# A change to a kernel

A Trainium2 kernel in Tile for eight cores. Each change is traced through the code before it is run; then its result is given, and at the end why.

## The inputs

From the reference program:

~~~python
kernel_name = 'mk_recurrent_d1_jaxref_r8_3e0b0f'
~~~

The reference program's inputs, by name, type and shape, before any split over the cores:

~~~text
L0_attn_x: bfloat16 [8, 512, 128]
L0_attn_Wq: bfloat16 [128, 128]
L0_attn_Wk: bfloat16 [128, 128]
L0_attn_Wv: bfloat16 [128, 128]
L0_attn_Wo: bfloat16 [128, 128]
L0_attn_compressibility: bfloat16 [16, 1, 1]
L0_attn_phase_threshold: bfloat16 [16, 1, 1]
L0_ffn_norm1_w: bfloat16 [128]
L0_ffn_norm2_w: bfloat16 [128]
L0_ffn_wq: bfloat16 [128, 128]
L0_ffn_wk: bfloat16 [128, 128]
L0_ffn_wv: bfloat16 [128, 128]
L0_ffn_wo: bfloat16 [128, 128]
L0_ffn_router_w: bfloat16 [128, 8]
L0_ffn_sh_gate: bfloat16 [128, 256]
L0_ffn_sh_up: bfloat16 [128, 256]
L0_ffn_sh_down: bfloat16 [256, 128]
L0_ffn_e_gate: bfloat16 [8, 128, 256]
L0_ffn_e_up: bfloat16 [8, 128, 256]
L0_ffn_e_down: bfloat16 [8, 256, 128]
~~~

## The kernel

This version passes the check below.

~~~python
import numpy as np
import ml_dtypes
import concourse.bass as bass
import concourse.tile as tile
from concourse import mybir
F32 = mybir.dt.float32
BF = mybir.dt.bfloat16
F16 = mybir.dt.float16
AF = mybir.ActivationFunctionType
OP = mybir.AluOpType
AX = mybir.AxisListType
RSQ8 = 8.0**-0.5
def input_shard_spec():
    return {"L0_attn_x": (("core_a", "core_b", "hbm"), None, None)}
def _consts():
    p = np.arange(128)
    ident = np.eye(128, dtype=np.float32)
    causal = (p[:, None] <= p[None, :]).astype(np.float32)
    rep = (p % 32) // 8
    maskB = np.stack([rep == 2, rep == 1, np.where(p % 32 // 2 == 12, -1.0, 0.0)], axis=1).astype(np.float32)
    maskA = (((p[:, None] % 32) // 16 == np.arange(2)[None, :]) & (p[:, None] % 16 < 8)).astype(np.float32)
    oneA = (((p[:, None] % 32) // 16 == np.arange(2)[None, :]) & (p[:, None] % 16 == 8)).astype(np.float32)
    iota = np.tile(np.arange(8, dtype=np.float32)[None, :], (128, 1))
    selA = np.zeros((16, 4, 128), np.float32)
    for g in range(2):
        for pp in range(128):
            i, b, r = pp // 32, (pp % 32) // 16, pp % 16
            h = 4 * i + 2 * g + b
            if r < 8:
                selA[h, 2 * g, pp] = 1.0
            elif r == 8:
                selA[h, 2 * g + 1, pp] = 1.0
    f32 = np.concatenate([maskB, maskA, oneA, iota, ident], axis=1).astype(np.float32)
    selE = np.zeros((8, 8, 128), np.float32)
    for e in range(8):
        selE[e, e, :] = 1.0
    bf = np.concatenate([ident, causal, causal], axis=1)
    b16 = ml_dtypes.bfloat16
    return f32, selA.reshape(16, 512), bf.astype(b16), selE.reshape(8, 1024).astype(b16)
def kernel(tc, ins, outs):
    nc = tc.nc
    out = outs[0]
    cf_np, sA_np, cb_np, sE_np = _consts()
    cf_d = nc.inline_tensor(cf_np, name="consts_f")
    sA_d = nc.inline_tensor(sA_np, name="consts_sa")
    cb_d = nc.inline_tensor(cb_np, name="consts_b")
    sE_d = nc.inline_tensor(sE_np, name="consts_se")
    I = {k[3:]: v[tuple(slice(None) for _ in v.shape)] for k, v in ins.items()}
    with (
        tc.sbuf_pool(name="cst", bufs=1) as cst,
        tc.sbuf_pool(name="wrk", bufs=2) as wrk,
        tc.psum_pool(name="pss", bufs=3) as pss,
        tc.psum_pool(name="psa", bufs=1) as psa,
    ):
        def sb(name, shape, dt=F32):
            return cst.tile(list(shape), dt, name=name)
        def ps2(dt=F32):
            return pss.tile([128, 2, 512 if dt == F32 else 1024], dt, tag="s", name="s")
        def bankof(tag, shape=(128, 512), dt=F32):
            return psa.tile(list(shape), dt, tag=tag, name=tag)
        x = sb("x", [128, 4, 128], BF)
        nc.sync.dma_start(out=x[:], in_=I["attn_x"][0].rearrange("(p t) d -> p t d", t=4))
        cb = sb("cb", cb_np.shape, BF)
        nc.scalar.dma_start(out=cb[:], in_=cb_d[:, :])
        wA = sb("wA", [128, 4, 128], BF)
        small = sb("small", [128, 4], BF)
        nc.scalar.dma_start(out=small[0:16, 2:3], in_=I["attn_compressibility"].rearrange("h a b -> h (a b)"))
        nc.sync.dma_start(out=wA[:, 0, :], in_=I["attn_Wq"][:, :])
        nc.scalar.dma_start(out=small[0:16, 3:4], in_=I["attn_phase_threshold"].rearrange("h a b -> h (a b)"))
        nc.sync.dma_start(out=wA[:, 1, :], in_=I["attn_Wk"][:, :])
        nc.scalar.preload_act_table_set("natural_log_exp_and_others")
        selA = sb("selA", [16, 512])
        nc.sync.dma_start(out=selA[:], in_=sA_d[:, :])
        cf = sb("cf", cf_np.shape)
        nc.sync.dma_start(out=cf[:], in_=cf_d[:, :])
        wB = sb("wB", [128, 4, 128], BF)
        nc.gpsimd.dma_start(out=wA[:, 2, :], in_=I["attn_Wv"][:, :])
        nc.gpsimd.dma_start(out=wB[:, 0, :], in_=I["ffn_wq"][:, :])
        nc.sync.dma_start(out=wB[:, 1, :], in_=I["ffn_wk"][:, :])
        nc.sync.dma_start(out=small[:, 0:1], in_=I["ffn_norm1_w"].unsqueeze(1))
        nc.sync.dma_start(out=wB[:, 2, :], in_=I["ffn_wv"][:, :])
        nc.sync.dma_start(out=wA[:, 3, :], in_=I["attn_Wo"][:, :])
        nc.sync.dma_start(out=wB[:, 3, :], in_=I["ffn_wo"][:, :])
        nc.sync.dma_start(out=small[:, 1:2], in_=I["ffn_norm2_w"].unsqueeze(1))
        rw = sb("rw", [128, 8], BF)
        nc.sync.dma_start(out=rw[:], in_=I["ffn_router_w"][:, :])
        selE = sb("selE", [8, 1024], BF)
        nc.sync.dma_start(out=selE[:], in_=sE_d[:, :])
        gw = sb("gw", [128, 9, 256], BF)
        uw = sb("uw", [128, 9, 256], BF)
        dw = sb("dw", [128, 9, 2, 128], BF)
        nc.sync.dma_start(out=gw[:, 8, :], in_=I["ffn_sh_gate"][:, :])
        nc.sync.dma_start(out=uw[:, 8, :], in_=I["ffn_sh_up"][:, :])
        nc.sync.dma_start(out=dw[:, 8], in_=I["ffn_sh_down"].rearrange("(f p) d -> p f d", p=128))
        for h in range(2):
            es = slice(4 * h, 4 * h + 4)
            nc.sync.dma_start(out=gw[:, es, :], in_=I["ffn_e_gate"][es].rearrange("e d f -> d e f"))
            nc.sync.dma_start(out=uw[:, es, :], in_=I["ffn_e_up"][es].rearrange("e d f -> d e f"))
            nc.sync.dma_start(
                out=dw[:, es].rearrange("p e f d -> p (e f) d"),
                in_=I["ffn_e_down"][es].rearrange("e (f p) d -> p (e f) d", p=128),
            )
        maskB, oneB, maskA, oneA, iota = cf[:, 0:2], cf[:, 2:3], cf[:, 3:5], cf[:, 5:7], cf[:, 7:15]
        identf = cf[:, 15:143]
        identb, causal = cb[:, 0:128], cb[:, 128:384]
        mhalf = sb("mhalf", [128, 2])
        nc.gpsimd.memset(mhalf[:], -0.5)
        wqA = sb("wqA", [128, 2, 128], BF)
        wkA = sb("wkA", [128, 2, 128], BF)
        nc.gpsimd.memset(wqA[:].bitcast(F32), 0.0)
        nc.gpsimd.memset(wkA[:].bitcast(F32), 0.0)
        vA = sb("vA", [128, 16, 2, 96], BF)
        vB = sb("vB", [128, 16, 2, 96], F16)
        for v in (vA, vB):
            nc.gpsimd.memset(v[:, :, :, 16:48].bitcast(F32), 0.0)
            for mh in range(2):
                nc.gpsimd.memset(v[:, :, mh, :].rearrange("p a (m c) -> p a m c", c=48)[:, :, :, 8:16], 1.0)
        st = sb("st", [128, 4, 6])
        mv = sb("mv", [128, 4, 2])
        for t in range(4):
            nc.vector.bn_stats(st[:, t, :], x[:, t, :])
        for t in range(4):
            nc.vector.bn_aggr(mv[:, t, :], st[:, t, :])
        vv = sb("vv", [128, 2, 4])
        nc.vector.tensor_scalar(vv[:, 0, :], mv[:, :, 1], 1e-5, None, op0=OP.add)
        nc.vector.tensor_scalar(vv[:, 1, :], mv[:, :, 1], 1.0 + 1e-6, 1e-11, op0=OP.mult, op1=OP.add)
        lv = sb("lv", [128, 2, 4])
        nc.scalar.activation(lv[:], vv[:], AF.Ln)
        rr = sb("rr", [128, 2, 4])
        nc.scalar.activation(rr[:], lv[:], AF.Exp, scale=-0.5)
        rA, rB = rr[:, 0, :], rr[:, 1, :]
        xn = sb("xn", [128, 4, 128], BF)
        hn = sb("hn", [128, 4, 128])
        xn32 = sb("xn32", [128, 4, 128])
        for t in range(4):
            nc.vector.tensor_scalar(xn[:, t, :], x[:, t, :], mv[:, t, 0:1], rA[:, t : t + 1], op0=OP.subtract, op1=OP.mult)
        sv = sb("sv", [16, 8])
        nc.scalar.activation(sv[:, 0:1], small[0:16, 2:3], AF.Abs)
        nc.scalar.activation(sv[:, 1:2], sv[:, 0:1], AF.Exp, scale=-1.0)
        nc.scalar.activation(sv[:, 2:3], sv[:, 1:2], AF.Ln, bias=1.0)
        nc.vector.tensor_scalar(sv[:, 3:4], small[0:16, 2:3], 0.0, 1e-6, op0=OP.max, op1=OP.add)
        nc.vector.tensor_tensor(sv[:, 4:5], sv[:, 2:3], sv[:, 3:4], op=OP.add)
        nc.vector.reciprocal(sv[:, 5:6], sv[:, 4:5])
        nc.vector.tensor_scalar(sv[:, 6:7], sv[:, 5:6], RSQ8, None, op0=OP.mult)
        nc.vector.scalar_tensor_tensor(sv[:, 7:8], small[0:16, 3:4], -1.0, sv[:, 5:6], op0=OP.mult, op1=OP.mult)
        ptw = ps2(BF)
        for n in range(2):
            nc.tensor.transpose(ptw[:, 0, 128 * n : 128 * n + 128], wA[:, n, :], identb)
        for n, dst in enumerate((wqA, wkA)):
            src = ptw[:, 0, 128 * n : 128 * n + 128].rearrange("p (i g c) -> p g i c", i=4, g=2)
            for g in range(2):
                d = dst[:, g, :].rearrange("p (c s) -> p c s", s=16)[:, :, 0:8]
                nc.scalar.activation(d, src[:, g].rearrange("p i (b d) -> p i b d", b=2), AF.Copy)
        pxt = ps2(BF)
        for t in range(4):
            nc.tensor.transpose(pxt[:, 0, 128 * t : 128 * t + 128], xn[:, t, :], identb)
        xT = sb("xT", [128, 512], BF)
        nc.scalar.activation(xT[:].rearrange("c (p t) -> c t p", t=4), pxt[:, 0, 0:512].rearrange("c (t p) -> c t p", t=4), AF.Copy)
        psc = ps2()
        for g in range(2):
            nc.tensor.matmul(psc[:, 0, 2 * g : 2 * g + 1], lhsT=selA[:, 256 * g : 256 * g + 128], rhs=sv[:, 6:7], start=True, stop=True)
            nc.tensor.matmul(psc[:, 0, 2 * g + 1 : 2 * g + 2], lhsT=selA[:, 256 * g + 128 : 256 * g + 256], rhs=sv[:, 7:8], start=True, stop=True)
        sbA = sb("sbA", [128, 4])
        nc.vector.tensor_copy(sbA[:], psc[:, 0, 0:4])
        nrm = sb("nrm", [128, 2])
        nc.gpsimd.tensor_copy(nrm[:, 0:1], small[:, 0:1])
        for t in range(4):
            nc.gpsimd.tensor_scalar(hn[:, t, :], x[:, t, :], mv[:, t, 0:1], rB[:, t : t + 1], op0=OP.subtract, op1=OP.mult)
        qA = sb("qA", [128, 2, 512], BF)
        kA = sb("kA", [128, 4, 512], BF)
        def projA(g):
            pq = ps2()
            nc.tensor.matmul(pq[:, 0, :], lhsT=wqA[:, g, :], rhs=xT[:], start=True, stop=True)
            nc.tensor.matmul(pq[:, 1, :], lhsT=wkA[:, g, :], rhs=xT[:], start=True, stop=True)
            nc.vector.tensor_scalar(qA[:, g, :], pq[:, 0, :], sbA[:, 2 * g : 2 * g + 1], sbA[:, 2 * g + 1 : 2 * g + 2], op0=OP.mult, op1=OP.add)
            for b in range(2):
                if b == 0 and g == 0:
                    nc.scalar.activation(kA[:, 2 * g + b, :], pq[:, 1, :], AF.Identity, bias=oneA[:, b : b + 1], scale=maskA[:, b : b + 1])
                else:
                    nc.vector.tensor_scalar(kA[:, 2 * g + b, :], pq[:, 1, :], maskA[:, b : b + 1], oneA[:, b : b + 1], op0=OP.mult, op1=OP.add)
        wvo = sb("wvo", [128, 2, 128], BF)
        hT = sb("hT", [128, 512], BF)
        hL = sb("hL", [128, 512], BF)
        wrep = sb("wrep", [128, 2, 4, 4, 4, 8], BF)
        nc.gpsimd.memset(wrep[:].rearrange("p n m i r d -> p (n m i) r d")[:, :, 3, :], 0.0)
        qkB = sb("qkB", [128, 2, 4, 512], BF)
        def wv_prep():
            ptv = ps2(BF)
            for n in range(2):
                nc.tensor.transpose(ptv[:, 0, 128 * n : 128 * n + 128], wA[:, 2 + n, :], identb)
            nc.vector.tensor_copy(wvo[:].rearrange("p n c -> p (n c)"), ptv[:, 0, 0:256])
        def h_prep():
            pht = ps2()
            for t in range(4):
                nc.tensor.transpose(pht[:, 0, 128 * t : 128 * t + 128], hn[:, t, :], identf)
            nc.vector.tensor_scalar(hT[:], pht[:, 0, :], nrm[:, 0:1], None, op0=OP.mult)
            nc.vector.scalar_tensor_tensor(hL[:], pht[:, 0, :], nrm[:, 0:1], hT[:], op0=OP.mult, op1=OP.subtract)
        def wrep_prep(n):
            for m in range(4):
                src = wB[:, n, :].rearrange("p (i m d) -> p m i d", i=4, m=4)[:, m]
                nc.gpsimd.tensor_copy(wrep[:, n, m, :, 0:3, :], src.unsqueeze(2).broadcast_to([128, 4, 3, 8]))
        def vproj(dst, parts, w):
            pv = ps2()
            for t in range(4):
                for n, lhs in enumerate(parts):
                    nc.tensor.matmul(pv[:, 0, 128 * t : 128 * t + 128], lhsT=lhs[:, 128 * t : 128 * t + 128], rhs=w, start=n == 0, stop=n == len(parts) - 1)
            src = pv[:, 0, :].rearrange("p (a h m c) -> p a h m c", a=16, h=2, m=2)
            for mh in range(2):
                d = dst[:, :, mh, :].rearrange("p a (m c) -> p a m c", c=48)[:, :, :, 0:8]
                nc.vector.tensor_copy(d, src[:, :, mh])
        def projB(m):
            pq = ps2()
            for n in range(2):
                w = wrep[:, n, m].rearrange("p i r d -> p (i r d)")
                nc.tensor.matmul(pq[:, n, :], lhsT=w, rhs=hT[:], start=True, stop=False)
                nc.tensor.matmul(pq[:, n, :], lhsT=w, rhs=hL[:], start=False, stop=True)
            hm = wrk.tile([128, 2, 512], BF, tag="hm", name="hm", bufs=2)
            nc.vector.tensor_scalar(hm[:, 0, :], pq[:, 0, :], maskB[:, 0:1], None, op0=OP.mult)
            nc.vector.tensor_scalar(hm[:, 1, :], pq[:, 1, :], maskB[:, 1:2], oneB, op0=OP.mult, op1=OP.add)
            nc.vector.tensor_tensor(qkB[:, :, m, :], pq[:], hm[:], op=OP.subtract)
        acc = {}
        def bank(key, tag):
            if key not in acc:
                acc[key] = bankof(tag)
            return acc[key]
        def vsl(v, kt, i, m):
            return v[:, kt * 4 + i, m // 2, 32 * (m % 2) : 32 * (m % 2) + 32]
        def s_B(hf, m, kp, p):
            ps = ps2()
            for k in range(2):
                kt = 2 * kp + k
                for j in range(2):
                    i = 2 * p + j
                    r = slice(32 * i, 32 * i + 32)
                    nc.tensor.matmul(ps[:, j, 256 * k : 256 * k + 256], lhsT=qkB[r, 1, m, 128 * kt : 128 * kt + 128], rhs=qkB[r, 0, m, 256 * hf : 256 * hf + 256], start=True, stop=True)
            return ps
        def act_B(hf, m, kp, p, ps):
            P = wrk.tile([128, 2, 2, 256], BF, tag="PB", name="PB", bufs=6)
            nc.scalar.activation(P[:].rearrange("p a b c -> p (a b c)"), ps[:].rearrange("p a b -> p (a b)"), AF.Exp, scale=RSQ8)
            return P
        def av_B(hf, m, kp, Ps):
            X = bank(("B", hf), "accB")
            for k in range(2):
                kt = 2 * kp + k
                first, last = (m % 2 == 0 and kt == 0), (m % 2 == 1 and kt == 3)
                for i in range(4):
                    nc.tensor.matmul(X[32 * i : 32 * i + 32, 256 * (m // 2) : 256 * (m // 2) + 256], lhsT=vsl(vB, kt, i, m), rhs=Ps[i // 2][:, i % 2, k, :], start=first, stop=last, skip_group_check=True)
        A_N = (512, 512, 256)
        A_D = (128, 256, 128)
        A_P = (((0, 0, 0, 512),), ((3, 0, 384, 128), (1, 128, 128, 384)), ((2, 0, 256, 256),))
        def s_A(m, p, kind):
            ps = ps2()
            for kt, c, q0, nq in A_P[kind]:
                for j in range(2):
                    i = 2 * p + j
                    r = slice(32 * i, 32 * i + 32)
                    nc.tensor.matmul(ps[:, j, c : c + nq], lhsT=kA[r, m, 128 * kt : 128 * kt + 128], rhs=qA[r, m // 2, q0 : q0 + nq], start=True, stop=True)
            return ps
        def act_A(m, p, kind, ps):
            n = A_N[kind]
            T = wrk.tile([128, 2, 512], F32, tag="T", name="T", bufs=12)
            nc.scalar.activation(T[:, :, 0:n], ps[:, :, 0:n], AF.Sigmoid, scale=2.0)
            return T
        def dve_A(m, p, kind, T):
            n, nd = A_N[kind], A_D[kind]
            P = wrk.tile([128, 2, 512], BF, tag="PA", name="PA", bufs=12)
            nc.vector.scalar_tensor_tensor(P[:, :, 0:n], T[:, :, 0:n], -1.0, T[:, :, 0:n], op0=OP.add, op1=OP.mult)
            mk = causal[:, 0:nd].unsqueeze(1).broadcast_to([128, 2, nd])
            nc.gpsimd.tensor_tensor(P[:, :, 0:nd], P[:, :, 0:nd], mk, op=OP.mult)
            return P
        def av_A(m, p, kind, P):
            X = bank(("A", m // 2), "accA")
            for kt, c, q0, nq in A_P[kind]:
                first = m % 2 == 0 and kt == 0
                last = m % 2 == 1 and kt == 2
                for j in range(2):
                    i = 2 * p + j
                    nc.tensor.matmul(X[32 * i : 32 * i + 32, q0 : q0 + nq], lhsT=vsl(vA, kt, i, m), rhs=P[:, j, c : c + nq], start=first, stop=last, skip_group_check=True)
        ZA = sb("ZA", [128, 16, 32], F16)
        sA = sb("sA", [128, 512])
        def finish_A(mh):
            X = bank(("A", mh), "accA")
            TX = wrk.tile([128, 16, 2, 16], F32, tag="TX", name="TX", bufs=2)
            nc.vector.transpose(TX[:].rearrange("p a b c -> p (a b c)"), X[:])
            rd = wrk.tile([128, 16, 2], F32, tag="rd", name="rd", bufs=2)
            nc.vector.tensor_scalar(rd[:], TX[:, :, :, 8], -2.5e-7, None, op0=OP.add)
            nc.vector.reciprocal(rd[:], rd[:])
            zz = ZA[:].rearrange("p a (h m d) -> p a h m d", h=2, m=2)[:, :, mh]
            nc.vector.tensor_tensor(zz, TX[:, :, :, 0:8], rd[:].unsqueeze(3).broadcast_to([128, 16, 2, 8]), op=OP.mult)
        def post_A():
            ctxA = sb("ctxA", [128, 512], F16)
            nc.vector.transpose(ctxA[:], ZA[:].rearrange("p a b -> p (a b)"))
            cv = ctxA[:].rearrange("c (p t) -> c t p", t=4)
            pa = bankof("accA")
            for t in range(4):
                nc.tensor.matmul(pa[:, 128 * t : 128 * t + 128], lhsT=cv[:, t, :], rhs=wvo[:, 1, :], start=True, stop=True)
            nc.vector.tensor_copy(sA[:], pa[:])
        X2 = sb("X2", [128, 512])
        h2b = sb("h2b", [128, 512], BF)
        xe = sb("xe", [128, 8, 512], BF)
        def chain(hf):
            def w(name, shape, dt=F32):
                return wrk.tile(list(shape), dt, tag=name, name=name, bufs=2)
            hs = slice(256 * hf, 256 * hf + 256)
            cs = [slice(256 * hf + 128 * t, 256 * hf + 128 * t + 128) for t in range(2)]
            ctx, X = w("ctxB", [128, 256], F16), bank(("B", hf), "accB")
            TX = w("TXB", [128, 2, 8, 2, 16])
            nc.vector.transpose(TX[:].rearrange("p h a b c -> p (h a b c)"), X[:])
            rd = w("rdB", [128, 2, 8, 2])
            nc.vector.reciprocal(rd[:], TX[:, :, :, :, 8])
            Z = w("ZB", [128, 8, 32], F16)
            for mh in range(2):
                zz = Z[:].rearrange("p a (h m d) -> p a h m d", h=2, m=2)[:, :, mh]
                nc.vector.tensor_tensor(zz, TX[:, mh, :, :, 0:8], rd[:, mh].unsqueeze(3).broadcast_to([128, 8, 2, 8]), op=OP.mult)
            nc.vector.transpose(ctx[:], Z[:].rearrange("p a b -> p (a b)"))
            yield
            px = bankof("accA")
            for t in range(2):
                nc.tensor.matmul(px[:, 128 * t : 128 * t + 128], lhsT=ctx[:, 128 * t : 128 * t + 128], rhs=wB[:, 3, :], start=True, stop=True)
            nc.vector.tensor_tensor(X2[:, hs], px[:, 0:256], xn32[:].rearrange("p t d -> p (t d)")[:, hs], op=OP.add)
            ms, junk, r2 = w("ms", [128, 2]), w("junk", [128, 256]), w("r2", [128, 2])
            for t in range(2):
                nc.vector.scalar_tensor_tensor(junk[:, 128 * t : 128 * t + 128], X2[:, cs[t]], 1.0 / 128, X2[:, cs[t]], op0=OP.mult, op1=OP.mult, accum_out=ms[:, t : t + 1])
            nc.vector.tensor_scalar(ms[:], ms[:], 1e-6, None, op0=OP.add)
            nc.gpsimd.tensor_tensor(r2[:], ms[:], mhalf[:], op=OP.pow)
            yield
            h2, ph2 = w("h2", [128, 256]), bankof("accA")
            for t in range(2):
                c = slice(128 * t, 128 * t + 128)
                nc.vector.tensor_scalar(h2[:, c], X2[:, cs[t]], r2[:, t : t + 1], None, op0=OP.mult)
                nc.tensor.transpose(ph2[:, c], h2[:, c], identf)
            h2l = w("h2l", [128, 256], BF)
            nc.vector.tensor_scalar(h2b[:, hs], ph2[:, 0:256], nrm[:, 1:2], None, op0=OP.mult)
            nc.vector.scalar_tensor_tensor(h2l[:], ph2[:, 0:256], nrm[:, 1:2], h2b[:, hs], op0=OP.mult, op1=OP.subtract)
            yield
            pl = bankof("accA", (128, 2, 8))
            for t in range(2):
                nc.tensor.matmul(pl[:, t, :], lhsT=h2b[:, cs[t]], rhs=rw[:], start=True, stop=False)
                nc.tensor.matmul(pl[:, t, :], lhsT=h2l[:, 128 * t : 128 * t + 128], rhs=rw[:], start=False, stop=True)
            lg, mx, ix = w("lg", [128, 2, 8]), w("mx", [128, 2, 8]), w("ix", [128, 2, 8], mybir.dt.uint32)
            nc.vector.tensor_copy(lg[:], pl[:])
            for t in range(2):
                nc.vector.max(mx[:, t, :], lg[:, t, :])
            ee, th = w("ee", [128, 2, 8]), w("th", [128, 2, 8])
            nc.vector.tensor_tensor(ee[:], mx[:], mx[:, :, 0:1].broadcast_to([128, 2, 8]), op=OP.subtract)
            nc.scalar.activation(th[:], ee[:], AF.Tanh, scale=0.5)
            for t in range(2):
                nc.vector.max_index(ix[:, t, :], mx[:, t, :], lg[:, t, :])
            ixf = w("ixf", [128, 2, 2])
            nc.vector.tensor_copy(ixf[:], ix[:, :, 0:2])
            oh = w("oh", [128, 2, 2, 8])
            io = iota.unsqueeze(1).broadcast_to([128, 2, 8])
            for k in range(2):
                nc.vector.tensor_tensor(oh[:, k], io, ixf[:, :, k : k + 1].broadcast_to([128, 2, 8]), op=OP.is_equal)
            yield
            om, sm, dd, u = w("om", [128, 2, 8]), w("sm", [128, 2]), w("dd", [128, 2]), w("u", [128, 2])
            nc.vector.tensor_scalar(om[:], th[:], -1.0, 1.0, op0=OP.mult, op1=OP.add)
            nc.vector.reciprocal(om[:], om[:])
            nc.vector.scalar_tensor_tensor(om[:], th[:], 1.0, om[:], op0=OP.add, op1=OP.mult)
            nc.vector.reduce_sum(sm[:], om[:], axis=AX.X)
            nc.vector.reciprocal(sm[:], sm[:])
            nc.vector.scalar_tensor_tensor(dd[:], om[:, :, 1], -1.0, sm[:], op0=OP.add, op1=OP.mult)
            nc.scalar.activation(u[:], dd[:], AF.Tanh, scale=-0.5)
            w12 = w("w12", [128, 2, 2])
            nc.vector.tensor_scalar(w12[:, :, 0], u[:], 0.5, 0.5, op0=OP.mult, op1=OP.add)
            nc.vector.tensor_scalar(w12[:, :, 1], u[:], -0.5, 0.5, op0=OP.mult, op1=OP.add)
            for k in range(2):
                nc.vector.tensor_tensor(oh[:, k], oh[:, k], w12[:, :, k : k + 1].broadcast_to([128, 2, 8]), op=OP.mult)
            cmb = w("cmb", [128, 2, 8], BF)
            nc.vector.tensor_tensor(cmb[:], oh[:, 0], oh[:, 1], op=OP.add)
            yield
            pct, cT = bankof("accA", (128, 1024), BF), w("cT", [8, 256], BF)
            for t in range(2):
                nc.tensor.transpose(pct[0:8, 128 * t : 128 * t + 128], cmb[:, t, :], identb)
            nc.vector.tensor_copy(cT[:], pct[0:8, 0:256])
            for g in range(2):
                yield
                pc = ps2()
                for k in range(4):
                    e = 4 * g + k
                    nc.tensor.matmul(pc[:, k // 2, 256 * (k % 2) : 256 * (k % 2) + 256], lhsT=selE[:, 128 * e : 128 * e + 128], rhs=cT[:], start=True, stop=True)
                pcv = pc[:].rearrange("p a (b n) -> p (a b) n", b=2)
                nc.vector.tensor_tensor(xe[:, 4 * g : 4 * g + 4, hs], pcv, h2b[:, hs].unsqueeze(1).broadcast_to([128, 4, 256]), op=OP.mult)
        units = [("A", m, p, kind) for m in range(4) for kind in range(3) for p in range(2)]
        units += [("B", hf, m, kp, p) for hf in range(2) for m in range(4) for kp in range(2) for p in range(2)]
        n_A = 24
        def a_due(n):
            ready = 12.0 + 0.96 * n + 2.5 * (n > 8) + 2.5 * (n > 14)
            return int(1 + ((ready - 9.5) / 0.76 if ready < 29 else n_A + (ready - 29) / 0.9))
        every = [sb(f"every{h}", [128, 8, 256], BF) for h in range(2)]
        mine = [sb(f"mine{h}", [128, 256], BF) for h in range(2)]
        eorder = [8] + list(range(8))
        xf = x[:].rearrange("p t d -> p (t d)")
        ov = out.rearrange("r (p t) d -> p r t d", t=4)
        with tc.manual_schedule():
            projA(0)
            todo = {}
            def at(step, f, *a):
                todo.setdefault(step, []).append((f, a))
            at(0, wrep_prep, 0)
            at(1, wrep_prep, 1)
            at(1, wv_prep)
            at(3, vproj, vA, (xT,), wvo[:, 0, :])
            at(5, h_prep)
            at(7, projA, 1)
            at(9, projB, 0)
            at(11, vproj, vB, (hT, hL), wB[:, 2, :])
            at(15, projB, 1)
            at(27, projB, 2)
            at(31, projB, 3)
            def pool_misc():
                nc.gpsimd.tensor_copy(nrm[:, 1:2], small[:, 1:2])
                for t in range(4):
                    nc.gpsimd.tensor_scalar(xn32[:, t, :], x[:, t, :], mv[:, t, 0:1], rA[:, t : t + 1], op0=OP.subtract, op1=OP.mult)
            at(26, pool_misc)
            ch = [chain(0), chain(1)]
            def step_chain(hf):
                next(ch[hf], None)
            b1 = n_A + 16
            for k, s in enumerate((0, 3, 6, 8, 10, 12, 13, 14)):
                at(b1 + s + 1, step_chain, 0)
            state = {}
            dq = []
            def s_of(n):
                if n < len(units):
                    u = units[n]
                    state[n] = (s_A if u[0] == "A" else s_B)(*u[1:])
            last_a = max(a_due(n | 1) for n in range(n_A))
            for n in range(n_A):
                due = a_due(n | 1)
                def go(n=n):
                    av_A(*units[n][1:], state.pop(("P", n)))
                    if n == 11:
                        finish_A(0)
                    if n == 23:
                        finish_A(1)
                        post_A()
                at(due, go)
            s_of(0)
            s_of(1)
            for n in range(len(units)):
                s_of(n + 2)
                u = units[n]
                if u[0] == "A":
                    T = act_A(*u[1:], state.pop(n))
                    state["P", n] = dve_A(*u[1:], T)
                else:
                    state["P", n] = act_B(*u[1:], state.pop(n))
                    if u[4]:
                        at(n + 1, av_B, *u[1:4], (state.pop(("P", n - 1)), state.pop(("P", n))))
                for f, a in todo.pop(n, []):
                    f(*a)
            for k in sorted(todo):
                for f, a in todo[k]:
                    f(*a)
            with tc.collective(replica_groups=[list(range(8))], shared_outs=[every[0][:], every[1][:]], sems=2) as cc:
                def down(hf, py, hh, e, first, last):
                    for f in range(2):
                        for tt in range(2):
                            nc.tensor.matmul(py[:, 128 * tt : 128 * tt + 128], lhsT=hh[:, 256 * f + 128 * tt : 256 * f + 128 * tt + 128], rhs=dw[:, e, f, :], start=first and f == 0 and tt == 0, stop=last and f == 1, skip_group_check=True)
                def final(hf, py):
                    hs = slice(256 * hf, 256 * hf + 256)
                    fin = wrk.tile([128, 256], F32, tag="fin", name="fin")
                    nc.vector.tensor_tensor(fin[:], py[:, 0:256], X2[:, hs], op=OP.add)
                    gg = wrk.tile([128, 256], F32, tag="gg", name="gg")
                    nc.scalar.activation(gg[:], fin[:], AF.Silu)
                    nc.vector.tensor_tensor(gg[:], gg[:], sA[:, hs], op=OP.mult)
                    nc.vector.tensor_tensor(mine[hf][:], gg[:], xf[:, hs], op=OP.add)
                    cc.remote_dma_broadcast_einops(every[hf][:], mine[hf][:], remote_sem=cc.sems[hf], repeat="R p f -> S p R f")
                pend = []
                step_chain(1)
                chain_at = {0: 1, 1: 1, 3: 1, 4: 1, 6: 1, 7: 2, 8: 1}
                for k in range(18):
                    hf, n = divmod(k, 9)
                    e = eorder[n]
                    hs = slice(256 * hf, 256 * hf + 256)
                    if n == 0:
                        py = bankof("accB" if hf == 0 else "accA")
                    pr = ps2()
                    pg, pu = pr[:, 0, :], pr[:, 1, :]
                    src = h2b[:, hs] if e == 8 else xe[:, e, hs]
                    for f in range(2):
                        nc.tensor.matmul(pg[:, 256 * f : 256 * f + 256], lhsT=gw[:, e, 128 * f : 128 * f + 128], rhs=h2b[:, hs], start=True, stop=True)
                    for f in range(2):
                        nc.tensor.matmul(pu[:, 256 * f : 256 * f + 256], lhsT=uw[:, e, 128 * f : 128 * f + 128], rhs=src, start=True, stop=True)
                    sg = wrk.tile([128, 512], BF, tag="sg", name="sg", bufs=4)
                    nc.scalar.activation(sg[:], pg, AF.Silu)
                    hh = wrk.tile([128, 512], BF, tag="hh", name="hh", bufs=4)
                    nc.vector.tensor_tensor(hh[:], pu, sg[:], op=OP.mult)
                    pend.append((down, (hf, py, hh, e, n == 0, n == 8)))
                    if n == 8:
                        pend.append((final, (hf, py)))
                    while len(pend) > 2:
                        f_, a_ = pend.pop(0)
                        f_(*a_)
                    for _ in range(chain_at.get(k, 0)):
                        step_chain(1)
                for f_, a_ in pend:
                    f_(*a_)
                for hf in range(2):
                    cc.wait_inc(cc.sems[hf], 16, acquire=[every[hf][:]])
                    for q in range(2):
                        (nc.sync, nc.scalar)[q].dma_start(out=ov[:, 4 * q : 4 * q + 4, 2 * hf : 2 * hf + 2, :], in_=every[hf][:, 4 * q : 4 * q + 4, :].rearrange("p r (t d) -> p r t d", t=2))
~~~

## The check

Each version is built for the chip and then run in the instruction-level simulator with its race detector on. The run must end, and the outputs must be finite and agree with the reference within bounds. A version can fail by a data race, a semaphore race, a deadlock, NaN or inf, wrong values, a read of memory that it has not written, or a refusal by the build. The simulator fills memory that was never written with NaN and refuses most reads of bytes that still belong to an earlier tile. Tile gives a tile its slot at its first write; tiles of one tag take their slots in the order in which the code first writes them, while other ready work may be reordered; a deadlock over slots is found when the kernel is built.

## Change 1, to the kernel above

~~~diff
--- before.py
+++ after.py
@@ -21,22 +21,18 @@
     maskA = (((p[:, None] % 32) // 16 == np.arange(2)[None, :]) & (p[:, None] % 16 < 8)).astype(np.float32)
     oneA = (((p[:, None] % 32) // 16 == np.arange(2)[None, :]) & (p[:, None] % 16 == 8)).astype(np.float32)
     iota = np.tile(np.arange(8, dtype=np.float32)[None, :], (128, 1))
-    selA = np.zeros((16, 4, 128), np.float32)
+    selA = np.zeros((16, 2, 128), np.float32)
     for g in range(2):
         for pp in range(128):
-            i, b, r = pp // 32, (pp % 32) // 16, pp % 16
-            h = 4 * i + 2 * g + b
-            if r < 8:
-                selA[h, 2 * g, pp] = 1.0
-            elif r == 8:
-                selA[h, 2 * g + 1, pp] = 1.0
-    f32 = np.concatenate([maskB, maskA, oneA, iota, ident], axis=1).astype(np.float32)
+            selA[4 * (pp // 32) + 2 * g + (pp % 32) // 16, g, pp] = 1.0
+    rowA = np.stack([p % 16 < 8, p % 16 == 8] * 2, axis=1)
+    f32 = np.concatenate([maskB, maskA, oneA, iota, rowA, ident], axis=1).astype(np.float32)
     selE = np.zeros((8, 8, 128), np.float32)
     for e in range(8):
         selE[e, e, :] = 1.0
     bf = np.concatenate([ident, causal, causal], axis=1)
     b16 = ml_dtypes.bfloat16
-    return f32, selA.reshape(16, 512), bf.astype(b16), selE.reshape(8, 1024).astype(b16)
+    return f32, selA.reshape(16, 256), bf.astype(b16), selE.reshape(8, 1024).astype(b16)
 def kernel(tc, ins, outs):
     nc = tc.nc
     out = outs[0]
@@ -69,7 +65,7 @@
         nc.scalar.dma_start(out=small[0:16, 3:4], in_=I["attn_phase_threshold"].rearrange("h a b -> h (a b)"))
         nc.sync.dma_start(out=wA[:, 1, :], in_=I["attn_Wk"][:, :])
         nc.scalar.preload_act_table_set("natural_log_exp_and_others")
-        selA = sb("selA", [16, 512])
+        selA = sb("selA", [16, 256])
         nc.sync.dma_start(out=selA[:], in_=sA_d[:, :])
         cf = sb("cf", cf_np.shape)
         nc.sync.dma_start(out=cf[:], in_=cf_d[:, :])
@@ -101,7 +97,7 @@
                 in_=I["ffn_e_down"][es].rearrange("e (f p) d -> p (e f) d", p=128),
             )
         maskB, oneB, maskA, oneA, iota = cf[:, 0:2], cf[:, 2:3], cf[:, 3:5], cf[:, 5:7], cf[:, 7:15]
-        identf = cf[:, 15:143]
+        rowA, identf = cf[:, 15:19], cf[:, 19:147]
         identb, causal = cb[:, 0:128], cb[:, 128:384]
         mhalf = sb("mhalf", [128, 2])
         nc.gpsimd.memset(mhalf[:], -0.5)
@@ -151,33 +147,34 @@
             for g in range(2):
                 d = dst[:, g, :].rearrange("p (c s) -> p c s", s=16)[:, :, 0:8]
                 nc.scalar.activation(d, src[:, g].rearrange("p i (b d) -> p i b d", b=2), AF.Copy)
+        psc = bankof("accB")
+        for g in range(2):
+            nc.tensor.matmul(psc[:, 2 * g : 2 * g + 2], lhsT=selA[:, 128 * g : 128 * g + 128], rhs=sv[:, 6:8], start=True, stop=True)
+        sbA = sb("sbA", [128, 4])
+        nc.vector.tensor_tensor(sbA[:], psc[:, 0:4], rowA, op=OP.mult)
         pxt = ps2(BF)
         for t in range(4):
             nc.tensor.transpose(pxt[:, 0, 128 * t : 128 * t + 128], xn[:, t, :], identb)
         xT = sb("xT", [128, 512], BF)
+        nc.scalar.preload_act_table_set("sigmoid_and_others")
         nc.scalar.activation(xT[:].rearrange("c (p t) -> c t p", t=4), pxt[:, 0, 0:512].rearrange("c (t p) -> c t p", t=4), AF.Copy)
-        psc = ps2()
-        for g in range(2):
-            nc.tensor.matmul(psc[:, 0, 2 * g : 2 * g + 1], lhsT=selA[:, 256 * g : 256 * g + 128], rhs=sv[:, 6:7], start=True, stop=True)
-            nc.tensor.matmul(psc[:, 0, 2 * g + 1 : 2 * g + 2], lhsT=selA[:, 256 * g + 128 : 256 * g + 256], rhs=sv[:, 7:8], start=True, stop=True)
-        sbA = sb("sbA", [128, 4])
-        nc.vector.tensor_copy(sbA[:], psc[:, 0, 0:4])
         nrm = sb("nrm", [128, 2])
         nc.gpsimd.tensor_copy(nrm[:, 0:1], small[:, 0:1])
         for t in range(4):
             nc.gpsimd.tensor_scalar(hn[:, t, :], x[:, t, :], mv[:, t, 0:1], rB[:, t : t + 1], op0=OP.subtract, op1=OP.mult)
         qA = sb("qA", [128, 2, 512], BF)
         kA = sb("kA", [128, 4, 512], BF)
-        def projA(g):
-            pq = ps2()
-            nc.tensor.matmul(pq[:, 0, :], lhsT=wqA[:, g, :], rhs=xT[:], start=True, stop=True)
-            nc.tensor.matmul(pq[:, 1, :], lhsT=wkA[:, g, :], rhs=xT[:], start=True, stop=True)
-            nc.vector.tensor_scalar(qA[:, g, :], pq[:, 0, :], sbA[:, 2 * g : 2 * g + 1], sbA[:, 2 * g + 1 : 2 * g + 2], op0=OP.mult, op1=OP.add)
+        def projA(g, tq, tk):
+            pq = bankof(tq)
+            nc.tensor.matmul(pq[:], lhsT=wqA[:, g, :], rhs=xT[:], start=True, stop=True)
+            pk = bankof(tk)
+            nc.tensor.matmul(pk[:], lhsT=wkA[:, g, :], rhs=xT[:], start=True, stop=True)
+            nc.vector.tensor_scalar(qA[:, g, :], pq[:], sbA[:, 2 * g : 2 * g + 1], sbA[:, 2 * g + 1 : 2 * g + 2], op0=OP.mult, op1=OP.add)
             for b in range(2):
                 if b == 0 and g == 0:
-                    nc.scalar.activation(kA[:, 2 * g + b, :], pq[:, 1, :], AF.Identity, bias=oneA[:, b : b + 1], scale=maskA[:, b : b + 1])
+                    nc.scalar.activation(kA[:, 2 * g + b, :], pk[:], AF.Identity, bias=oneA[:, b : b + 1], scale=maskA[:, b : b + 1])
                 else:
-                    nc.vector.tensor_scalar(kA[:, 2 * g + b, :], pq[:, 1, :], maskA[:, b : b + 1], oneA[:, b : b + 1], op0=OP.mult, op1=OP.add)
+                    nc.vector.tensor_scalar(kA[:, 2 * g + b, :], pk[:], maskA[:, b : b + 1], oneA[:, b : b + 1], op0=OP.mult, op1=OP.add)
         wvo = sb("wvo", [128, 2, 128], BF)
         hT = sb("hT", [128, 512], BF)
         hL = sb("hL", [128, 512], BF)
@@ -185,39 +182,40 @@
         nc.gpsimd.memset(wrep[:].rearrange("p n m i r d -> p (n m i) r d")[:, :, 3, :], 0.0)
         qkB = sb("qkB", [128, 2, 4, 512], BF)
         def wv_prep():
-            ptv = ps2(BF)
+            ptv = bankof("accA", (128, 1024), BF)
             for n in range(2):
-                nc.tensor.transpose(ptv[:, 0, 128 * n : 128 * n + 128], wA[:, 2 + n, :], identb)
-            nc.vector.tensor_copy(wvo[:].rearrange("p n c -> p (n c)"), ptv[:, 0, 0:256])
+                nc.tensor.transpose(ptv[:, 128 * n : 128 * n + 128], wA[:, 2 + n, :], identb)
+            nc.vector.tensor_copy(wvo[:].rearrange("p n c -> p (n c)"), ptv[:, 0:256])
         def h_prep():
-            pht = ps2()
+            pht = bankof("accB")
             for t in range(4):
-                nc.tensor.transpose(pht[:, 0, 128 * t : 128 * t + 128], hn[:, t, :], identf)
-            nc.vector.tensor_scalar(hT[:], pht[:, 0, :], nrm[:, 0:1], None, op0=OP.mult)
-            nc.vector.scalar_tensor_tensor(hL[:], pht[:, 0, :], nrm[:, 0:1], hT[:], op0=OP.mult, op1=OP.subtract)
+                nc.tensor.transpose(pht[:, 128 * t : 128 * t + 128], hn[:, t, :], identf)
+            nc.vector.tensor_scalar(hT[:], pht[:], nrm[:, 0:1], None, op0=OP.mult)
+            nc.vector.scalar_tensor_tensor(hL[:], pht[:], nrm[:, 0:1], hT[:], op0=OP.mult, op1=OP.subtract)
         def wrep_prep(n):
             for m in range(4):
                 src = wB[:, n, :].rearrange("p (i m d) -> p m i d", i=4, m=4)[:, m]
                 nc.gpsimd.tensor_copy(wrep[:, n, m, :, 0:3, :], src.unsqueeze(2).broadcast_to([128, 4, 3, 8]))
-        def vproj(dst, parts, w):
-            pv = ps2()
+        def vproj(dst, parts, w, tag):
+            pv = bankof(tag)
             for t in range(4):
                 for n, lhs in enumerate(parts):
-                    nc.tensor.matmul(pv[:, 0, 128 * t : 128 * t + 128], lhsT=lhs[:, 128 * t : 128 * t + 128], rhs=w, start=n == 0, stop=n == len(parts) - 1)
-            src = pv[:, 0, :].rearrange("p (a h m c) -> p a h m c", a=16, h=2, m=2)
+                    nc.tensor.matmul(pv[:, 128 * t : 128 * t + 128], lhsT=lhs[:, 128 * t : 128 * t + 128], rhs=w, start=n == 0, stop=n == len(parts) - 1)
+            src = pv[:].rearrange("p (a h m c) -> p a h m c", a=16, h=2, m=2)
             for mh in range(2):
                 d = dst[:, :, mh, :].rearrange("p a (m c) -> p a m c", c=48)[:, :, :, 0:8]
                 nc.vector.tensor_copy(d, src[:, :, mh])
-        def projB(m):
-            pq = ps2()
-            for n in range(2):
-                w = wrep[:, n, m].rearrange("p i r d -> p (i r d)")
-                nc.tensor.matmul(pq[:, n, :], lhsT=w, rhs=hT[:], start=True, stop=False)
-                nc.tensor.matmul(pq[:, n, :], lhsT=w, rhs=hL[:], start=False, stop=True)
-            hm = wrk.tile([128, 2, 512], BF, tag="hm", name="hm", bufs=2)
-            nc.vector.tensor_scalar(hm[:, 0, :], pq[:, 0, :], maskB[:, 0:1], None, op0=OP.mult)
-            nc.vector.tensor_scalar(hm[:, 1, :], pq[:, 1, :], maskB[:, 1:2], oneB, op0=OP.mult, op1=OP.add)
-            nc.vector.tensor_tensor(qkB[:, :, m, :], pq[:], hm[:], op=OP.subtract)
+        def projB(n, m, tag):
+            pq = bankof(tag)
+            w = wrep[:, n, m].rearrange("p i r d -> p (i r d)")
+            nc.tensor.matmul(pq[:], lhsT=w, rhs=hT[:], start=True, stop=False)
+            nc.tensor.matmul(pq[:], lhsT=w, rhs=hL[:], start=False, stop=True)
+            hm = wrk.tile([128, 512], BF, tag="hm", name="hm", bufs=2)
+            if n == 0:
+                nc.vector.tensor_scalar(hm[:], pq[:], maskB[:, 0:1], None, op0=OP.mult)
+            else:
+                nc.vector.tensor_scalar(hm[:], pq[:], maskB[:, 1:2], oneB, op0=OP.mult, op1=OP.add)
+            nc.vector.tensor_tensor(qkB[:, n, m, :], pq[:], hm[:], op=OP.subtract)
         acc = {}
         def bank(key, tag):
             if key not in acc:
@@ -314,7 +312,7 @@
                 nc.vector.tensor_tensor(zz, TX[:, mh, :, :, 0:8], rd[:, mh].unsqueeze(3).broadcast_to([128, 8, 2, 8]), op=OP.mult)
             nc.vector.transpose(ctx[:], Z[:].rearrange("p a b -> p (a b)"))
             yield
-            px = bankof("accA")
+            px = bankof("accB")
             for t in range(2):
                 nc.tensor.matmul(px[:, 128 * t : 128 * t + 128], lhsT=ctx[:, 128 * t : 128 * t + 128], rhs=wB[:, 3, :], start=True, stop=True)
             nc.vector.tensor_tensor(X2[:, hs], px[:, 0:256], xn32[:].rearrange("p t d -> p (t d)")[:, hs], op=OP.add)
@@ -324,7 +322,7 @@
             nc.vector.tensor_scalar(ms[:], ms[:], 1e-6, None, op0=OP.add)
             nc.gpsimd.tensor_tensor(r2[:], ms[:], mhalf[:], op=OP.pow)
             yield
-            h2, ph2 = w("h2", [128, 256]), bankof("accA")
+            h2, ph2 = w("h2", [128, 256]), bankof("accB")
             for t in range(2):
                 c = slice(128 * t, 128 * t + 128)
                 nc.vector.tensor_scalar(h2[:, c], X2[:, cs[t]], r2[:, t : t + 1], None, op0=OP.mult)
@@ -333,7 +331,7 @@
             nc.vector.tensor_scalar(h2b[:, hs], ph2[:, 0:256], nrm[:, 1:2], None, op0=OP.mult)
             nc.vector.scalar_tensor_tensor(h2l[:], ph2[:, 0:256], nrm[:, 1:2], h2b[:, hs], op0=OP.mult, op1=OP.subtract)
             yield
-            pl = bankof("accA", (128, 2, 8))
+            pl = bankof("accB", (128, 2, 8))
             for t in range(2):
                 nc.tensor.matmul(pl[:, t, :], lhsT=h2b[:, cs[t]], rhs=rw[:], start=True, stop=False)
                 nc.tensor.matmul(pl[:, t, :], lhsT=h2l[:, 128 * t : 128 * t + 128], rhs=rw[:], start=False, stop=True)
@@ -369,7 +367,7 @@
             cmb = w("cmb", [128, 2, 8], BF)
             nc.vector.tensor_tensor(cmb[:], oh[:, 0], oh[:, 1], op=OP.add)
             yield
-            pct, cT = bankof("accA", (128, 1024), BF), w("cT", [8, 256], BF)
+            pct, cT = bankof("accB", (128, 1024), BF), w("cT", [8, 256], BF)
             for t in range(2):
                 nc.tensor.transpose(pct[0:8, 128 * t : 128 * t + 128], cmb[:, t, :], identb)
             nc.vector.tensor_copy(cT[:], pct[0:8, 0:256])
@@ -381,61 +379,60 @@
                     nc.tensor.matmul(pc[:, k // 2, 256 * (k % 2) : 256 * (k % 2) + 256], lhsT=selE[:, 128 * e : 128 * e + 128], rhs=cT[:], start=True, stop=True)
                 pcv = pc[:].rearrange("p a (b n) -> p (a b) n", b=2)
                 nc.vector.tensor_tensor(xe[:, 4 * g : 4 * g + 4, hs], pcv, h2b[:, hs].unsqueeze(1).broadcast_to([128, 4, 256]), op=OP.mult)
-        units = [("A", m, p, kind) for m in range(4) for kind in range(3) for p in range(2)]
-        units += [("B", hf, m, kp, p) for hf in range(2) for m in range(4) for kp in range(2) for p in range(2)]
-        n_A = 24
-        def a_due(n):
-            ready = 12.0 + 0.96 * n + 2.5 * (n > 8) + 2.5 * (n > 14)
-            return int(1 + ((ready - 9.5) / 0.76 if ready < 29 else n_A + (ready - 29) / 0.9))
         every = [sb(f"every{h}", [128, 8, 256], BF) for h in range(2)]
         mine = [sb(f"mine{h}", [128, 256], BF) for h in range(2)]
         eorder = [8] + list(range(8))
         xf = x[:].rearrange("p t d -> p (t d)")
         ov = out.rearrange("r (p t) d -> p r t d", t=4)
+        units = []
+        for g in range(2):
+            units += [("A", m, p, kind) for m in (2 * g, 2 * g + 1) for kind in range(3) for p in range(2)]
+            units += [("B", g, m, kp, p) for m in range(4) for kp in range(2) for p in range(2)]
         with tc.manual_schedule():
-            projA(0)
+            projA(0, "accB", "accA")
             todo = {}
             def at(step, f, *a):
                 todo.setdefault(step, []).append((f, a))
-            at(0, wrep_prep, 0)
-            at(1, wrep_prep, 1)
-            at(1, wv_prep)
-            at(3, vproj, vA, (xT,), wvo[:, 0, :])
-            at(5, h_prep)
-            at(7, projA, 1)
-            at(9, projB, 0)
-            at(11, vproj, vB, (hT, hL), wB[:, 2, :])
-            at(15, projB, 1)
-            at(27, projB, 2)
-            at(31, projB, 3)
             def pool_misc():
                 nc.gpsimd.tensor_copy(nrm[:, 1:2], small[:, 1:2])
                 for t in range(4):
                     nc.gpsimd.tensor_scalar(xn32[:, t, :], x[:, t, :], mv[:, t, 0:1], rA[:, t : t + 1], op0=OP.subtract, op1=OP.mult)
-            at(26, pool_misc)
             ch = [chain(0), chain(1)]
             def step_chain(hf):
                 next(ch[hf], None)
-            b1 = n_A + 16
-            for k, s in enumerate((0, 3, 6, 8, 10, 12, 13, 14)):
-                at(b1 + s + 1, step_chain, 0)
+            def flush_A(n0):
+                for n in (n0, n0 + 1):
+                    av_A(*units[n][1:], state.pop(("P", n)))
+            at(0, wrep_prep, 0)
+            at(0, wrep_prep, 1)
+            at(1, h_prep)
+            at(2, projB, 0, 0, "accA")
+            at(3, projB, 1, 0, "accB")
+            at(5, projB, 0, 1, "accA")
+            at(6, projB, 1, 1, "accB")
+            at(8, vproj, vB, (hT, hL), wB[:, 2, :], "accB")
+            at(9, wv_prep)
+            at(11, projB, 0, 2, "accA")
+            at(12, projB, 1, 2, "accA")
+            at(14, projB, 0, 3, "accA")
+            at(16, projB, 1, 3, "accA")
+            at(18, vproj, vA, (xT,), wvo[:, 0, :], "accA")
+            at(19, pool_misc)
+            for k, stp in enumerate((20, 21, 22, 23, 24, 25)):
+                at(stp, flush_A, 2 * k)
+            at(25, finish_A, 0)
+            at(25, projA, 1, "accA", "accA")
+            for k, stp in enumerate((29, 32, 35, 37, 39, 40, 41, 42)):
+                at(stp, step_chain, 0)
+            for k, stp in enumerate((43, 45, 47, 48, 50, 52)):
+                at(stp, flush_A, 28 + 2 * k)
+            at(52, finish_A, 1)
+            at(53, post_A)
             state = {}
-            dq = []
             def s_of(n):
                 if n < len(units):
                     u = units[n]
                     state[n] = (s_A if u[0] == "A" else s_B)(*u[1:])
-            last_a = max(a_due(n | 1) for n in range(n_A))
-            for n in range(n_A):
-                due = a_due(n | 1)
-                def go(n=n):
-                    av_A(*units[n][1:], state.pop(("P", n)))
-                    if n == 11:
-                        finish_A(0)
-                    if n == 23:
-                        finish_A(1)
-                        post_A()
-                at(due, go)
             s_of(0)
             s_of(1)
             for n in range(len(units)):
@@ -448,7 +445,7 @@
                     state["P", n] = act_B(*u[1:], state.pop(n))
                     if u[4]:
                         at(n + 1, av_B, *u[1:4], (state.pop(("P", n - 1)), state.pop(("P", n))))
-                for f, a in todo.pop(n, []):
+                for f, a in sorted(todo.pop(n, []), key=lambda z: z[0] is not av_B):
                     f(*a)
             for k in sorted(todo):
                 for f, a in todo[k]:
@@ -469,13 +466,13 @@
                     cc.remote_dma_broadcast_einops(every[hf][:], mine[hf][:], remote_sem=cc.sems[hf], repeat="R p f -> S p R f")
                 pend = []
                 step_chain(1)
-                chain_at = {0: 1, 1: 1, 3: 1, 4: 1, 6: 1, 7: 2, 8: 1}
+                chain_at = {2: 1, 4: 1, 5: 1, 7: 1, 8: 2, 9: 2}
                 for k in range(18):
                     hf, n = divmod(k, 9)
                     e = eorder[n]
                     hs = slice(256 * hf, 256 * hf + 256)
                     if n == 0:
-                        py = bankof("accB" if hf == 0 else "accA")
+                        py = bankof("accA" if hf == 0 else "accB")
                     pr = ps2()
                     pg, pu = pr[:, 0, :], pr[:, 1, :]
                     src = h2b[:, hs] if e == 8 else xe[:, e, hs]
~~~

### Trace

1. The hunks in order:
   - `selA` shrinks to [16, 2, 128]. `rowA` (4 columns) joins `f32`, and `identf` moves to 19:147.
   - The `psc` matmuls move to tag `accB` with a two-column rhs, and `sbA` becomes a product with `rowA`.
   - A second table preload, "sigmoid_and_others", is added.
   - `projA`, `wv_prep`, `h_prep`, `vproj` and `projB` leave the pool tag "s" for `accA`/`accB`. `projB` now does one n per call.
   - Chain scratch moves from `accA` to `accB`.
   - `units` becomes A0-11, B12-27, A28-39, B40-55. The `at` steps are new and `a_due`, `n_A` and `b1` go.
   - Entries of one step are sorted with `av_B` first. `chain_at` changes and the two `py` tags swap.

2. Constants. The widths are maskB 3, maskA 2, oneA 2, iota 8, which makes 15; rowA 4 makes 19; ident 128 makes 147. `cf[:, 15:19], cf[:, 19:147]` matches. `np.stack([...] * 2, axis=1)` gives [128, 4] booleans, cast by `astype(np.float32)`. The column pattern is (r<8, r==8, r<8, r==8).

3. Is `sbA` the same? `rhs=sv[:, 6:8]` gives column 2g = sv6[h] and 2g+1 = sv7[h], with h = 4i+2g+b as before. Multiplying by `rowA` zeroes rows outside r<8 or r==8, as the old selector did. All 16 rows of `sv` are written. One input is PSUM and one SBUF, which the Trainium skill's PSUM page allows on VectorE (at most one tensor from PSUM). The g=1 start clears bits, not the data of g=0. The values are equal.

4. Table preload. The Copy after it is in every set. Sigmoid and Exp units now alternate in blocks, and the Trainium skill's ScalarE page says a back-end pass puts a load before each activation that needs one. The cost is time, not values.

5. PSUM space. Tag "s" takes 3 × 2 banks, and `accA` and `accB` one each: 8 banks. The (128, 1024) BF tile is 2 KiB, one bank. It fits exactly.

6. `accB` by step: psc, then projA(0) `pq`, h_prep at 1, projB at 3 and 6, vproj vB at 8. The first `av_B` comes from unit 13 at step 14 and opens ("B",0). Units 12-27 end with `av_B` at 28. Chain 0 starts at 29 and transposes that bank.

7. Do chain 0's scratch tiles meet ("B",1)? Its eight resumptions are at 29, 32, 35, 37, 39, 40, 41, 42: ctx, px, ph2, pl, om, pct, g=0, g=1. The last `accB` use is `pct`, at 40, with its `cT` copy in the same resumption. ("B",1) is first written by unit 41's `av_B` at 42. The order holds, two steps apart.

8. `accA` by step: projA(0) `pk`, projB at 2 and 5, wv_prep at 9, projB at 11, 12, 14, 16, vproj vA at 18. Then `flush_A` at 20-25 fills ("A",0), with finish_A(0) at 25 reading it. projA(1) follows at 25. `flush_A` at 43-52 fills ("A",1), finish_A(1) is at 52, post_A at 53, `py` hf=0 after. In step 25 the list order is flush, finish, projA, and the stable sort keeps it.

9. The riskiest spot is `at(25, projA, 1, "accA", "accA")`. Both `pq` and `pk` want the only `accA` slot, and `pk`'s matmul is written before the `tensor_scalar` that reads `pq`. Is that a cycle? TensorE reaches `pk`'s matmul and needs `pq` released. The release needs only `qA[:, g, :], pq[:]` on VectorE. That instruction needs `pq`'s matmul, `sbA` and earlier VectorE work (finish_A(0), which needs the flushes already ahead on TensorE), never `pk`. The two kA reads of `pk` come after it on VectorE; g=1 sends nothing to ScalarE. So the engine queues have no cycle. In the build, the first write of `pk` waits while other ready work, the VectorE read, may go ahead. Only a builder that follows code order strictly across engines would stick here; the printed behaviour says otherwise.

10. Is each operand ready before use?
    - B units m=0 begin at 12, so `s_of(12)` runs at n=10; projB(.,0) is at 2 and 3.
    - m=1: s_of(16) at 14, with projB at 5 and 6.
    - m=2: s_of(20) at 18, with projB at 11 and 12.
    - m=3: s_of(24) at 22, with projB at 14 and 16.
    - A unit 28 (m=2): s_of at 26, with projA(1) at 25.
    - vB is at 8 before 14. wvo is at 9 before vA at 18, and vA precedes flush at 20.
    - `wrep` is at 0 before projB at 2. `xn32` and `nrm[:, 1:2]` are at 19 before chain steps 32 and 35.

11. The `PA` ring has 12 slots. Units 0-11 write 12 tiles and none is read by `av_A` before step 20: exactly 12 live. Unit 28 is the thirteenth; flushes 0-10 have all been written by 25. Units 28-39 are again 12, flushed from 43 with no A unit after. `T` also has 12 and dies at dve_A. `PB`: a pair dies at n+1, so at most about four of six are live.

12. Tag "s" with 3 slots: at step n, tiles n+1 and n+2 remain live after act n. Chain's `pc` at 41 and 42 takes the third, and its read is in the same call. Next, s_of(44) at 42 finds that slot free. No stall closes on itself.

13. Accumulation. For ("A",0), units 0 and 1 (m=0, kind 0, kt=0) start all four row groups over 512 columns, and the rest accumulate. In B, m=2's start at columns 256:512 clears bits over the bank, but the m=0,1 group is complete by then, so its data stay.

14. The tail. Leftover `todo` holds the last `av_B` at 56, drained before step_chain(1). Chain 1 resumptions: initial 1, then k=2 (px), 4 (ph2, h2b), 5 (pl), 7, 8 (pct and g=0), 9 (g=1, and one exhausted `next` returning None). `h2b` for hf=1 is needed at k=9; xe e=0 at k=10; xe e=4 at k=14. All are written earlier. `py` hf=1 on `accB` is first written when k=10 pops down9, after `pct` at k=8. `py` hf=0 on `accA` is first written at k=2, after post_A; its `final` is popped at k=10.

15. Names. No remaining line uses `n_A`, `b1` or `a_due`; the new signatures of projA, projB and vproj match every call. `hm` is now [128, 512], smaller than before. `bank(("B", hf), ...)` in chain finds its stored key, so no new tile arises.

16. Weighing: no wrong value, unwritten read or unordered access was found. The riskiest new access is `pk`'s write into the slot of `pq` at step 25, closed by the `qA` read on VectorE that needs nothing of `pk`. The remaining doubt is a build deadlock there. The forecast is a pass.

Verdict before the run: it passes the check (chance of passing: 79 in 100).

### Result

The version passed the check.

## Why change 1 passed

A near version read memory that it had not written, or went out of bounds:

~~~text
concourse.bass_interp.WorkerFailure: Worker process crashed during simulation: 1 (exit code 1), 2 (exit code 1), 3 (exit code 1), 4 (exit code 1), 5 (exit code 1), 6 (exit code 1), 7 (exit code 1), 8 (exit code 1)
Worker 1 raised RuntimeError: Attempt to read data for sbuf tensor kA_220 (id: 36) accessed memory that's uninitialized
(The other workers' errors are in this exception's `raised`, and on stderr.)
~~~

From that version to this one:

~~~diff
--- before.py
+++ after.py
@@ -422,5 +422,5 @@
                 at(stp, flush_A, 2 * k)
             at(25, finish_A, 0)
-            at(26, projA, 1, "accA", "accA")
+            at(25, projA, 1, "accA", "accA")
             for k, stp in enumerate((29, 32, 35, 37, 39, 40, 41, 42)):
                 at(stp, step_chain, 0)
~~~

The easiest place to break is when `projA` writes the second half of `kA` relative to the first unit that reads it. The code decides it: each trip runs `s_of(n + 2)` first and the entries of `todo.pop(n, [])` last.

`units` puts A in 0-11, B in 12-27 and A again from 28, so `s_of(28)` runs at the start of trip 26. It calls `s_A` with m=2, which reads `kA[r, m, ...]` and `qA[r, m // 2, ...]`, written only by `projA` with g=1.

With `at(25, projA, 1, "accA", "accA")` those writes come at the end of trip 25. The sort there is stable, so they also follow the last `flush_A` and `finish_A(0)`, which share the `accA` bank.

The near version's only difference is step 26: its `projA` came after `s_of(28)` in the same trip, so the matmuls read a half of `kA` that nothing had filled. The message names exactly that tensor: "sbuf tensor kA_220 ... uninitialized".

On a chip. No chip run of this version is shown, and a pass in the simulator leaves that open.

The trace in hindsight. The forecast was right. Step 10 decided it: "s_of at 26, with projA(1) at 25".

Step 16 put the risk elsewhere, on `pk` taking the slot of `pq`; the near run broke on the margin of step 10, which has no trip to spare: step 25 is the last that works.

Step 14 is false where it says `accB` "is first written when k=10 pops down9". At k=10 the list holds final, down9 and down10, and only final is popped; down9 goes at k=11. The conclusion stands, since `pct` is at k=8.

The pass settles the open doubt of steps 9 and 16 about a build deadlock between `pq` and `pk`.

To carry over. When a software-pipelined loop issues unit n+2 before it runs the work scheduled at step n, check that each producer is scheduled at least one step before the trip that issues its first reader, here step 25 for unit 28.
